# A change to a kernel

A Trainium2 kernel in raw Bass. Each change is traced through the code before it is run; then its result is given, and at the end why.

## The inputs

From the reference program:

~~~python
kernel_name = 'mk_xattn_ffn_d2_seqx_r4_b326c0'
~~~

The reference program's inputs, by name, type and shape:

~~~text
x: float32 [4, 1024, 256]
ctx_1024: float32 [4, 77, 256]
mask_BxS2_bk0: bool [4, 77]
mask_Bx1x1xS2_ff0: float32 [4, 1, 1, 77]
L0_xattn_Wq: float32 [256, 256]
L0_xattn_bq: float32 [256]
L0_xattn_Wk: float32 [256, 256]
L0_xattn_bk: float32 [256]
L0_xattn_Wv: float32 [256, 256]
L0_xattn_bv: float32 [256]
L0_xattn_Wo: float32 [256, 256]
L0_xattn_bo: float32 [256]
L0_ffn_W_r: float32 [256, 256]
L0_ffn_W_k: float32 [256, 256]
L0_ffn_W_v: float32 [256, 256]
L0_ffn_mu_r: float32 [256]
L0_ffn_mu_k: float32 [256]
L1_xattn_Wq: float32 [256, 1024]
L1_xattn_Wk: float32 [256, 1024]
L1_xattn_Wv: float32 [256, 1024]
L1_xattn_Wo: float32 [1024, 256]
L1_ffn_clip_x: float32 [1]
L1_ffn_clip_down: float32 [1]
L1_ffn_w_gate: float32 [704, 256]
L1_ffn_w_up: float32 [704, 256]
L1_ffn_w_down: float32 [256, 704]
~~~

## The kernel

This version passes the check below. Parts that the changes do not touch are left out, as marked.

~~~python
from contextlib import ExitStack
import concourse.bass as bass
from concourse import mybir
P = 128
F32 = mybir.dt.float32
BF16 = mybir.dt.bfloat16
F16 = mybir.dt.float16
I32 = mybir.dt.int32
U8 = mybir.dt.uint8
ALU = mybir.AluOpType
ACT = mybir.ActivationFunctionType
AX = mybir.AxisListType
RMAX = bass.bass_isa.ReduceOp.max
EPS = 1e-5
# ... lines 15 to 17 left out
ROUND = 1.5 * 2.0 ** 23
XN_SCALE = 2.0 ** 11
# ... lines 20 to 24 left out
def two_block_kernel(nc, x, ctx_in, keep_mask, add_mask, Wq0, bq0, Wk0, bk0, Wv0, bv0, Wo0, bo0,
# ... lines 26 to 28 left out
    L = ctx_in.shape[1]
    NC = D // P
    TB = S // P
    NT = B * TB
    HD = Wq1.shape[1]
    H = 16
# ... lines 35 to 37 left out
    KEYS = H * L
    NJ = -(-KEYS // P)
# ... lines 40 to 43 left out
    HG = [(0, 6), (6, 5), (11, 5)]
# ... lines 45 to 47 left out
    AG = [(0, 4), (4, 8), (8, NJ)]
# ... lines 49 to 52 left out
        done = [j for j in range(NJ) if chunk_pairs(j)[-1] == p]
        return done
    with ExitStack() as ctx:
        def sb(name, shape, dt=F32):
            return ctx.enter_context(nc.sbuf_tensor(name, shape, dt))
        def sem(name):
            return ctx.enter_context(nc.semaphore(name))
        x_sb = sb("x_sb", [P, NT, D])
        xn4 = sb("xn4", [P, NT, D])
# ... lines 62 to 68 stand in the diff
        sg = sb("sg", [P, NI])
        su = sb("su", [P, NI])
# ... lines 71 to 77 stand in the diff
            nonlocal o
            parts = [arena[:, o + e * n // 2:o + (e + 1) * n // 2].bitcast(F16) for e in range(2)]
            o += n
            return parts
        G1 = [g.rearrange("p (b c k) -> p b c k", b=B, c=NC) for g in pair(B * NC * KEYS)]
        VW1 = [w.rearrange("p (b j n) -> p b j n", b=B, j=NJ) for w in pair(B * NJ * D)]
        WqT1 = arena[:, o:o + NP * D].rearrange("p (q c) -> p q c", q=NP)
        o += NP * D
        Wk1s = arena[:, o:o + NC * HD].rearrange("p (c n) -> p c n", c=NC)
        o += NC * HD
        assert o <= NI * NT * P
        spare = xn4[:, :, :].rearrange("p t c -> p (t c)")
        o = 0
        Wv1s = spare[:, o:o + NC * HD].rearrange("p (c n) -> p c n", c=NC)
        o += NC * HD
        Wo1s = spare[:, o:o + NP * D].rearrange("p (q n) -> p q n", q=NP)
        o += NP * D
        VTz = spare[:, o:o + NP * SLOT].rearrange("p (q k) -> p q k", q=NP)
        o += NP * SLOT
        assert o <= NT * D
        cols = {}
        at = [0]
        def col(name, n=1):
            cols[name] = small[:, at[0]:at[0] + n]
            at[0] += n
            return cols[name]
        mur = col("mur", NC)
        muk = col("muk", NC)
# ... lines 106 to 120 stand in the diff
        mx3 = col("mx3", H)
        sum3 = col("sum3", H)
        rec3 = col("rec3", H)
        rec3s = col("rec3s", H)
        amax = col("amax", NT)
        amaxr = col("amaxr")
        amaxa = col("amaxa")
        isx = col("isx")
        sgx = col("sgx", NI)
# ... lines 130 to 132 left out
        hm1 = col("hm1")
        hma = col("hma")
        shs = col("shs")
        fq = col("fq", NI)
        wmx = col("wmx", 2)
        bounds = col("bounds", 5)
        boundsa = col("boundsa", 5)
        scales = col("scales", 2)
# ... lines 141 to 147 stand in the diff
        def wk(n, reset=None):
            if reset is not None:
                used[0] = reset
            r = work[:, used[0]:used[0] + n]
            used[0] += n
            assert used[0] <= 8704, used[0]
            return r
        WrT = wk(NC * D).rearrange("p (c n) -> p c n", c=NC)
# ... lines 156 to 165 left out
        xn1 = wk(D)
# ... lines 167 to 170 left out
        xn2 = wk(D)
# ... lines 172 to 181 left out
        def raw(n, dt=F32):
# ... lines 183 to 185 left out
            assert raw_at[0] <= B * NC * KEYS + B * NJ * D
# ... lines 187 to 216 left out
        ones3 = sb("ones3", [P, P], BF16)
        mask3 = sb("mask3", [P, B, L], BF16)
        used[0] = 0
        xn3 = wk(D)
        xT3 = [wk(D // 2).bitcast(F16).rearrange("p (c t) -> p c t", c=NC) for _ in range(2)]
        es = wk(KEYS)
        attn = wk(NJ * P)
        aTf = wk(NJ * P)
        aT = [wk(NJ * P // 2).bitcast(F16).rearrange("p (j t) -> p j t", j=NJ) for _ in range(2)]
# ... lines 226 to 232 left out
        hq = wk(NI * GW).rearrange("p (m t) -> p m t", m=NI)
        hu = wk(NI * GW // 2).bitcast(BF16).rearrange("p (m t) -> p m t", m=NI)
        hqb = wk(NI * GW // 2).bitcast(BF16).rearrange("p (m t) -> p m t", m=NI)
        yd = wk(GT * D).rearrange("p (t n) -> p t n", t=GT)
        yo = wk(GT * D).rearrange("p (t n) -> p t n", t=GT)
        def sems(*names):
            return {k: sem(k) for k in names}
        n0 = sems("w_attn0_loaded", "w_ffn0_loaded", "w_attn1_loaded", "w_ffn1_loaded", "small_loaded",
# ... lines 241 to 257 stand in the diff
                  "down_scaled", "out_ready", "out_stored")
        def wait(eng, s, v):
            if not isinstance(v, int) or v > 0:
                eng.wait_ge(s, v)
        def apart(eng):
            eng.sem_inc(n0["waits_held_apart"])
        units = []
        def weight_T(raw_w, dst):
            pieces = [(raw_w[:, r, c * P:(c + 1) * P], P, ident[:, :]) for c in range(NC) for r in range(NC)]
            units.append(("copy", pieces, dst.rearrange("p c n -> p (c n)"), P))
        weight_T(rWq0, WqT0)
        for c in range(NC):
            units.append(("copy", [(rctx[0:L, b, c * P:(c + 1) * P], L, ident[0:L, 0:L]) for b in range(B)],
# ... lines 271 to 274 left out
        units.append(("half", [(rWv[:, r, c * P:(c + 1) * P], P, ident[:, :]) for c in range(NC) for r in range(NC)],
                      WvT.rearrange("p c n -> p (c n)"), P))
        for q in range(0, NP, 2):
            pieces = [(rWq1[:, c, (q + e) * P:(q + e + 1) * P], P, ident[:, :]) for e in range(2) for c in range(NC)]
# ... lines 279 to 284 left out
        for q_, dst in ((gb, wgT), (ub, wuT)):
            for c in range(NC):
                units.append(("qT", [(q_[:, m, c * P:(c + 1) * P], P, identb[:, :]) for m in range(NI)],
                              dst[:, c, :], P))
        full = NI - 1
        units.append(("qT", [(db[:, c, m * P:(m + 1) * P], P, identb[:, :]) for m in range(4) for c in range(NC)],
                      wdT[:, 0:4, :].rearrange("p m n -> p (m n)"), P))
        units.append(("qT", [(db[:, c, 4 * P:5 * P], P, identb[:, :]) for c in range(NC)], wdT[:, 4, :], P))
        units.append(("qT", [(db[:, c, full * P:I], P, identb[:, :]) for c in range(NC)], wdT[0:IR, full, :], IR))
# ... lines 294 to 326 left out
        def tile(s):
            return x_sb[:, s, :]
        block = ctx.enter_context(nc.Block())
        @block.sync
        def _(sp):
            two = "(c p) n -> p c n"
            def load(dst, src, s):
                sp.dma_start(dst, src).then_inc(s, 16)
# ... lines 335 to 358 left out
            def store(g):
                sp.wait_ge(n4["out_ready"], g + 1)
                sp.dma_start(ov[:, bass.ds(g * GT, GT), :], yo).then_inc(n4["out_stored"], 16)
            with sp.Fori(0, NG) as g:
                store(g)
            sp.wait_ge(n4["out_stored"], 16 * NG)
        @block.gpsimd
        def _(pool):
# ... lines 367 to 389 stand in the diff
                    pool.wait_ge(n["relu_ready"], m + 1)
                    wait(pool, n["v_done"], m)
# ... lines 392 to 400 stand in the diff
                        wait(pool, n["xT2_ready"], j)
                    apart(pool)
                    if t:
                        carried = nc.gpsimd.tensor_copy(xT2[:, :, 0:1], xT2[:, :, P:P + 1])
                    else:
                        carried = nc.gpsimd.memset(xT2[:, :, 0:1], 0.0)
                    carried.then_inc(n["xT2_carried"], 1)
                    pool.wait_ge(n["xT2_carried"], j + 1)
                    pool.wait_ge(n["xT2_ready"], j + 1)
                    nc.gpsimd.tensor_tensor(dx, xT2[:, :, 1:P + 1], xT2[:, :, 0:P], ALU.subtract)\
                        .then_inc(n["shift_diff"], 1)
                if ffn:
                    pool.wait_ge(n["y2_ready"], m + 1)
                    nc.gpsimd.tensor_tensor(tile(m), tile(m), y2, ALU.add).then_inc(n["x_after_ffn0"], 1)
            pool.wait_ge(n0["bounds_found"], 6)
            nc.gpsimd.partition_all_reduce(boundsa, bounds, P, RMAX).then_inc(n0["bounds_shared"], 1)
            prologue_done(pool)
            run_steps(pool, step)
            pool.wait_ge(n1["vw_placed"], NP * B)
            pool.wait_ge(n1["x_after_ffn0"], NT)
            nc.gpsimd.memset(attn[:, KEYS:NJ * P], 0.0).then_inc(z, 1)
            pool.wait_ge(z, 4)
# ... lines 423 to 431 stand in the diff
                        pool.wait_ge(n["aT_high"], 3 * i + q + 1)
                        nc.gpsimd.tensor_tensor(aT[1][:, a:b_, :].rearrange("p j t -> p (j t)"),
                                                aTf[:, a * P:b_ * P],
                                                aT[0][:, a:b_, :].rearrange("p j t -> p (j t)"),
                                                ALU.subtract).then_inc(n["aT_ready"], 1)
                if soft:
                    wait(pool, n["attn3_transposed"], 3 * s)
                    pool.wait_ge(n["rec3_ready"], s + 1)
                    nc.gpsimd.tensor_tensor(attn[:, 0:KEYS].rearrange("p (h k) -> p h k", h=H),
                                            es.rearrange("p (h k) -> p h k", h=H),
                                            rec3s.unsqueeze(2).to_broadcast([P, H, L]),
                                            ALU.mult).then_inc(n["attn3_normalised"], 1)
# ... lines 444 to 448 left out
            def add_group(g):
                pool.wait_ge(n4["down_scaled"], 2 * g + 2)
                wait(pool, n4["out_stored"], 16 * g)
                nc.gpsimd.tensor_tensor(yo, yd, x_sb[:, bass.ds(g * GT, GT), :], ALU.add)\
# ... lines 453 to 457 left out
        def _(act):
            s = n0["small_loaded"]
            def load(dst, src):
                act.dma_start(dst, src, allow_slow_non_contiguous=True).then_inc(s, 16)
            for dst, src in ((mur, mu_r), (muk, mu_k), (bqc, bq0), (bkc, bk0), (bvc, bv0)):
                load(dst, src.rearrange("(c p) -> p c", p=P))
            load(boB, bo0.rearrange("(a n) -> a n", a=1).to_broadcast([P, D]))
            load(clipx, clip_x.rearrange("(a n) -> a n", a=1).to_broadcast([P, 1]))
            load(clipd, clip_down.rearrange("(a n) -> a n", a=1).to_broadcast([P, 1]))
            load(keep_u8, keep_mask.rearrange("b k -> (b k)").rearrange("(a n) -> a n", a=1).to_broadcast([P, B * L]))
            load(am3[0:3, :], add_mask.rearrange("b x y k -> (b x y k)").rearrange("(a n) -> a n", a=1)
                 .to_broadcast([3, B * L]))
            act.wait_ge(s, 160)
            for i, c in enumerate((clipx, clipd)):
                nc.scalar.activation(scr[:, i:i + 1], c, ACT.Exp, scale=-1.0).then_inc(n0["sigmoid_exps"], 1)
            def empty(u):
# ... lines 474 to 476 left out
                if kind == "copy":
                    _, pieces, dst, rows_ = units[u]
                    ins = nc.scalar.activation(dst, bank[0:rows_, 0:dst.shape[1]], ACT.Copy)
                elif kind == "qT":
                    _, pieces, dst, rows_ = units[u]
                    ins = nc.scalar.activation(dst, bank[0:rows_, :].bitcast(BF16)[:, 0:dst.shape[1]], ACT.Copy)
                else:
                    c = units[u][1]
                    dst, bias = (K0T, bkc) if kind == "K" else (V0T, bvc)
                    ins = nc.scalar.activation(dst[:, c, :], bank[:, 0:B * L], ACT.Identity, bias=bias[:, c:c + 1])
                ins.then_inc(n0["unit_out_scalar"], 1)
            for u in range(len(units)):
                if on_scalar[u]:
# ... lines 490 to 501 stand in the diff
                    nc.scalar.activation(kr, banks[1][:, 0:D], ACT.Relu).then_inc(n["relu_ready"], 1)
# ... lines 503 to 508 stand in the diff
                if mix:
                    act.wait_ge(n["xn2_transposed"], j + 1)
                    act.wait_ge(n["xT2_carried"], j + 1)
                    nc.scalar.activation(xT2[:, :, 1:P + 1], banks[3][:, 0:D].rearrange("p (c t) -> p c t", c=NC),
                                         ACT.Copy).then_inc(n["xT2_ready"], 1)
                if att:
                    act.wait_ge(n["probs0_transposed"], s + 1)
                    nc.scalar.activation(eT0[0:L, :], banks[4][0:L, 0:P], ACT.Copy).then_inc(n["eT0_ready"], 1)
                if ffn:
                    act.wait_ge(n["g_pair_done"], m + 1)
                    nc.scalar.activation(G1[0][:, pb, :, pp * PW:(pp + 1) * PW],
                                         banks[6][:, 0:NC * PW].rearrange("p (c k) -> p c k", c=NC),
                                         ACT.Copy, scale=scales[:, 0:1]).then_inc(n["g_high_placed"], 1)
                    act.wait_ge(n["vw_done"], m + 1)
                    js = chunks_after(pp)
                    nc.scalar.activation(VW1[0][:, pb, js[0]:js[-1] + 1, :],
                                         banks[7][:, 0:len(js) * D].rearrange("p (j n) -> p j n", n=D),
                                         ACT.Copy, scale=scales[:, 1:2]).then_inc(n["vw_high_placed"], 1)
            run_steps(act, step)
            def step3(s, ln3, soft, prod, tail):
                n, i = n3, s - 1
                def high(q):
                    act.wait_ge(n["attn3_transposed"], 3 * i + q + 1)
                    wait(act, n["attn3_out"], i)
                    a, b_ = AG[q]
# ... lines 534 to 545 stand in the diff
                if soft:
                    exps(0)
                if prod:
# ... lines 549 to 555 stand in the diff
                    nc.scalar.activation(xT3[0].rearrange("p c t -> p (c t)"), banks[3][:, 0:D], ACT.Copy,
                                         scale=XN_SCALE).then_inc(n["xT3_high"], 1)
            act.wait_ge(n1["x_after_ffn0"], NT)
            run_steps3(act, step3)
            def quantise(g):
                wait(act, n4["x_upper"], g)
                nc.scalar.activation(qf.rearrange("p (t c) -> p t c", t=GT), xn4[:, bass.ds(g * GT, GT), :],
                                     ACT.Copy, scale=isx, bias=ROUND).then_inc(n4["x_rounded"], 1)
            def place(g):
                act.wait_ge(n4["xq_transposed"], g + 1)
                nc.scalar.activation(xqT[:, :, bass.ds(g * GW, GW)],
                                     banks[0][:, :].bitcast(BF16).rearrange("p (c t) -> p c t", c=NC),
                                     ACT.Copy).then_inc(n4["xqT_ready"], 1)
            def silus(g):
                for m in range(NI):
                    act.wait_ge(n4["gate_done"], NI * g + m + 1)
                    wait(act, n4["h_ready"], NI * g + m - 1)
                    nc.scalar.activation(sil[:, m % 2, :], banks[1 + m % 2][:, :], ACT.Silu,
                                         scale=sgx[:, m:m + 1]).then_inc(n4["silu_ready"], 1)
# ... lines 575 to 586 left out
            def hquant(g):
                for e in range(2):
                    wait(act, n4["h_upper"], 2 * (g - 1) + e + 1)
                    for m in range(e * NI // 2, (e + 1) * NI // 2):
                        last = nc.scalar.activation(hq[:, m, :], hT[:, m, bass.ds(g * GW, GW)], ACT.Copy,
                                                    scale=fq[:, m:m + 1], bias=ROUND)
# ... lines 593 to 597 left out
        def _(dve):
# ... lines 599 to 610 left out
            v.tensor_scalar(maskneg, maskf, -1.0, -MASKED, ALU.add, ALU.mult).then_inc(ms, 1)
            for c in range(NC):
                v.tensor_copy(bqB[:, c, :], bqc[:, c:c + 1].to_broadcast([P, P])).then_inc(ms, 1)
            sg_ = n0["sigmoid_steps"]
            dve.wait_ge(n0["sigmoid_exps"], 2)
            v.tensor_scalar(sig127, scr, 1.0, None, ALU.add).then_inc(sg_, 1)
# ... lines 617 to 620 left out
            def empty(u):
# ... lines 622 to 624 left out
                if kind == "copy":
                    dst = units[u][2]
                    ins = v.tensor_copy(dst, bank[0:units[u][3], 0:dst.shape[1]])
                elif kind == "half":
                    dst = units[u][2]
                    ins = v.tensor_scalar(dst, bank[0:units[u][3], 0:dst.shape[1]], 0.5, None, ALU.mult)
# ... lines 631 to 634 left out
                elif kind == "row":
                    v.tensor_tensor(maskf, bank[:, 0:B * L], mask16, ALU.mult).then_inc(ms, 1)
                    dve.wait_ge(ms, 6)
                    ins = v.tensor_tensor(bias0.rearrange("p b k -> p (b k)"), maskf, maskneg, ALU.add)
                elif kind == "VW":
                    ins = v.tensor_tensor(VW0[0:L, units[u][1], :], bank[0:L, 0:D], boB[0:L, :], ALU.add)
# ... lines 641 to 651 left out
            for raw_w, chunks, scale, ints in ((gq, NI, sg, gb), (uq, NI, su, ub), (dq, NC, sd, db)):
                qchain(v.tensor_reduce(scale[:, :], raw_w, AX.X, ALU.max, apply_absolute_value=True))
                qchain(v.tensor_scalar(scale[:, :], scale[:, :], TINY, 1.0 / QMAX, ALU.max, ALU.mult))
                qchain(v.reciprocal(hmr[:, 0:chunks], scale[:, :]))
# ... lines 656 to 658 left out
                qchain(v.tensor_scalar(raw_w, raw_w, -QMAX - 1.0, ROUND, ALU.max, ALU.add))
                qchain(v.tensor_scalar(ints, raw_w, ROUND, None, ALU.subtract))
            for c in range(NC):
                qchain(v.tensor_copy(sdB[:, c, :], sd[:, c:c + 1].to_broadcast([P, P])))
# ... lines 663 to 670 left out
            for e, (w, r) in enumerate(((rWq1, P), (Wv1s, P), (Wk1s, P), (Wo1s, P), (rctx[0:L, :, :], L))):
                v.tensor_reduce(bounds[0:r, e:e + 1], w.rearrange("p a n -> p (a n)"), AX.X, ALU.max,
                                apply_absolute_value=True).then_inc(bf, 1)
            dve.wait_ge(n0["bounds_shared"], 1)
            sc = n0["scale_steps"]
            scn = [0]
            def schain(ins):
                scn[0] += 1
                ins.then_inc(sc, 1)
                dve.wait_ge(sc, scn[0])
# ... lines 681 to 687 left out
            schain(v.reciprocal(btmp, scales))
            schain(v.tensor_scalar(unscale[:, 0:1], btmp[:, 0:1], 1.0 / XN_SCALE, None, ALU.mult))
            schain(v.tensor_scalar(unscale[:, 1:2], btmp[:, 1:2], 1.0 / PROB_SCALE, None, ALU.mult))
            schain(v.tensor_scalar(mscale, scales[:, 0:1], XN_SCALE, None, ALU.mult))
            assert scn[0] == SCALE_STEPS
            a_ = n0["addmask_steps"]
            cnt = [0]
            def chain(ins):
# ... lines 696 to 702 stand in the diff
            for r in range(3):
                chain(v.tensor_copy(am3b[r][0:3, :], cur))
                if r < 2:
                    chain(v.tensor_tensor(am3p[r][0:3, :], cur, am3b[r][0:3, :], ALU.subtract))
                    cur = am3p[r][0:3, :]
            chain(v.tensor_scalar(am3r[0:3, :], am3b[0][0:3, :], ident[0:3, 0:1], None, ALU.mult))
            chain(v.scalar_tensor_tensor(am3p[2][0:3, :], am3b[1][0:3, :], ident[0:3, 1:2], am3r[0:3, :],
# ... lines 710 to 724 stand in the diff
                n, j, m = n1, s - 1, s - 2
# ... lines 726 to 736 stand in the diff
                                           banks[5][:, 0:L].unsqueeze(1).to_broadcast([P, 2, L]), float(DH) ** -0.5,
                                           halves.unsqueeze(2).to_broadcast([P, 2, L]),
                                           ALU.mult, ALU.mult)
                    v.tensor_tensor(VTz[:, pp, P:P + PW].rearrange("p (e k) -> p e k", e=2),
                                    banks[5][:, L:2 * L].unsqueeze(1).to_broadcast([P, 2, L]),
                                    halves.unsqueeze(2).to_broadcast([P, 2, L]), ALU.mult)\
                        .then_inc(n["kv_pair_placed"], 1)
                if att:
                    dve.wait_ge(n["scores0_done"], s + 1)
# ... lines 746 to 757 stand in the diff
                if mix:
                    dve.wait_ge(n["shift_diff"], j + 1)
                    wait(dve, n["r_done"], j)
                    for dst, mu in ((xr, mur), (xk, muk)):
                        for c in range(NC):
                            last = v.scalar_tensor_tensor(dst[:, c, :], dx[:, c, :], mu[:, c:c + 1], xT2[:, c, 0:P],
                                                          ALU.mult, ALU.add)
                    last.then_inc(n["mixed_ready"], 1)
                if ffn:
# ... lines 767 to 769 left out
                    v.scalar_tensor_tensor(y2, th, 1.0, banks[1][:, D:2 * D], ALU.add, ALU.mult)\
                        .then_inc(n["y2_ready"], 1)
                if ffn:
                    dve.wait_ge(n["g_high_placed"], m + 1)
                    g_at = (slice(None), pb, slice(None), slice(pp * PW, (pp + 1) * PW))
                    v.scalar_tensor_tensor(G1[1][g_at], banks[6][:, 0:NC * PW].rearrange("p (c k) -> p c k", c=NC),
                                           scales[:, 0:1], G1[0][g_at], ALU.mult, ALU.subtract)\
# ... lines 777 to 780 left out
                    v.scalar_tensor_tensor(VW1[1][w_at], banks[7][:, 0:len(js) * D].rearrange("p (j n) -> p j n", n=D),
                                           scales[:, 1:2], VW1[0][w_at], ALU.mult, ALU.subtract)\
                        .then_inc(n["vw_placed"], 1)
                if att:
                    dve.wait_ge(n["attn0_done"], s + 1)
                    dve.wait_ge(n["rec0_ready"], s + 1)
                    v.scalar_tensor_tensor(tile(s), banks[4][:, P:P + D], rec0, tile(s), ALU.mult, ALU.add)\
                        .then_inc(n["x_after_attn0"], 1)
# ... lines 789 to 804 stand in the diff
                    dve.wait_ge(n["exp3_done"], 3 * s + q + 1)
# ... lines 806 to 841 stand in the diff
                    v.scalar_tensor_tensor(xT3[1].rearrange("p c t -> p (c t)"), banks[3][:, 0:D], XN_SCALE,
                                           xT3[0].rearrange("p c t -> p (c t)"), ALU.mult, ALU.subtract)\
                        .then_inc(n["xT3_ready"], 1)
            dve.wait_ge(n1["x_after_ffn0"], NT)
            run_steps3(dve, step3)
            n = n4
            dve.wait_ge(n3["absmax_ready"], NT)
            v.tensor_reduce(amaxr, amax, AX.X, ALU.max).then_inc(n["xmax_steps"], 1)
# ... lines 850 to 856 left out
            def quantise(g):
                dve.wait_ge(n["x_rounded"], g + 1)
                v.tensor_scalar(qu, qf, ROUND, QMAX, ALU.subtract, ALU.min).then_inc(n["x_upper"], 1)
# ... lines 860 to 863 left out
            def hidden(g):
# ... lines 865 to 871 left out
                v.tensor_reduce(hmxv[:, g, :], hT[:, :, bass.ds(g * GW, GW)], AX.X, ALU.max,
# ... lines 873 to 881 left out
            v.tensor_reduce(hmr, hmx.rearrange("p (g m) -> p m g", g=NG), AX.X, ALU.max).then_inc(n["hmax_steps"], 1)
# ... lines 883 to 885 left out
            v.tensor_reduce(hm1, hmr, AX.X, ALU.max).then_inc(n["hmax_steps"], 1)
# ... lines 887 to 894 left out
            def quantise_h(g):
                for e in range(2):
                    half = slice(e * NI // 2, (e + 1) * NI // 2)
                    dve.wait_ge(n["h_rounded"], 2 * g + e + 1)
                    v.tensor_scalar(hu[:, half, :], hq[:, half, :], ROUND, QMAX, ALU.subtract, ALU.min)\
# ... lines 900 to 904 left out
            def scale_down(g):
                wait(dve, n["out_ready"], g)
                for e in range(2):
                    dve.wait_ge(n["down_done"], 2 * g + e + 1)
                    v.tensor_tensor(yd[:, 2 * e:2 * e + 2, :], banks[e][:, :].rearrange("p (t n) -> p t n", t=2),
                                    sdrow[:, :].unsqueeze(1).to_broadcast([P, 2, D]), ALU.mult)\
                        .then_inc(n["down_scaled"], 1)
            quantise_h(0)
            quantise_h(1)
            scale_down(0)
            with dve.Fori(1, NG - 1) as g:
                quantise_h(g + 1)
                scale_down(g)
            scale_down(NG - 1)
        @block.tensor
# ... lines 920 to 926 stand in the diff
                bank = banks[u % 8]
                if u in LOADED:
                    pe.wait_ge(LOADED[u], 64)
                if u >= 8:
                    pe.wait_ge(*emptied(u - 8))
                if kind in ("copy", "half", "qT"):
                    if kind == "qT":
                        pe.wait_ge(n0["w_quantised"], 1)
                    at_ = 0
                    view = bank[:, :].bitcast(BF16) if kind == "qT" else bank[:, :]
                    for src, w, idn in unit[1]:
                        last = nc.tensor.transpose(view[0:src.shape[1], at_:at_ + w], src, idn)
# ... lines 939 to 962 left out
                else:
                    for c in range(NC):
                        last = mm(bank[:, c * P:(c + 1) * P], sdB[:, c, :], ident[:, :], True, True)
# ... lines 966 to 968 left out
            def step(s, t, ln1, att, mix, ffn, pb, pp):
                n, j, m = n1, s - 1, s - 2
                if att:
                    pe.wait_ge(n["xn1_ready"], s + 1)
                    wait(pe, n["scores0_biased"], s)
                    for c in range(NC):
                        last = nc.tensor.transpose(banks[0][:, c * P:(c + 1) * P], xn1[:, c * P:(c + 1) * P], ident[:, :])
                    last.then_inc(n["xn1_transposed"], 1)
# ... lines 977 to 1006 left out
                if mix:
                    pe.wait_ge(n["xn2_ready"], j + 1)
                    wait(pe, n["xT2_ready"], j)
                    for c in range(NC):
                        last = nc.tensor.transpose(banks[3][:, c * P:(c + 1) * P], xn2[:, c * P:(c + 1) * P], ident[:, :])
                    last.then_inc(n["xn2_transposed"], 1)
                if att:
                    pe.wait_ge(n["probs0_ready"], s + 1)
                    wait(pe, n["x_after_attn0"], s)
                    nc.tensor.transpose(banks[4][0:L, 0:P], t0e, ident[:, :]).then_inc(n["probs0_transposed"], 1)
# ... lines 1017 to 1029 left out
                if att:
                    pe.wait_ge(n["eT0_ready"], s + 1)
                    mm(banks[4][:, P:P + D], eT0[0:L, :], VW0[0:L, batch(s), :], True, True)\
                        .then_inc(n["attn0_done"], 1)
            run_steps(pe, step)
            pe.wait_ge(n1["g_pair_placed"], NP * B)
            pe.wait_ge(n1["vw_placed"], NP * B)
            pe.wait_ge(n0["pads_zeroed"], 4)
            def step3(s, ln3, soft, prod, tail):
# ... lines 1039 to 1045 stand in the diff
                            mm(o_, xT3[l][:, c, :], G1[r][:, batch(s), c, h0 * L:(h0 + nh) * L],
                               c == 0 and l + r == 0, False)
                    mm(o_.rearrange("p (h k) -> p h k", h=nh), ones3[:, :],
                       mask3[:, bass.ds(batch(s), 1), :].to_broadcast([P, nh, L]), False, True)\
                        .then_inc(n["scores3_done"], 1)
                if soft:
                    pe.wait_ge(n["xT3_ready"], s + 1)
                    scores(0)
                if prod:
                    pe.wait_ge(n["attn3_normalised"], i + 1)
                    for q, (a, b_) in enumerate(AG):
                        wait(pe, n["aT_high"], 3 * (i - 1) + q + 1)
                        for jj in range(a, b_):
                            last = nc.tensor.transpose(banks[ABANK[q]][:, (jj - a) * P:(jj - a + 1) * P],
                                                       attn[:, jj * P:(jj + 1) * P], ident[:, :])
                        last.then_inc(n["attn3_transposed"], 1)
                if soft:
                    scores(1)
                    scores(2)
                if ln3:
                    pe.wait_ge(n["xn3_ready"], s + 2)
                    wait(pe, n["xT3_ready"], s + 1)
                    for c in range(NC):
                        last = nc.tensor.transpose(banks[3][:, c * P:(c + 1) * P], xn3[:, c * P:(c + 1) * P], ident[:, :])
                    last.then_inc(n["xn3_transposed"], 1)
                if prod:
                    wait(pe, n["x_after_attn3"], i)
                    for q, (a, b_) in enumerate(AG):
                        pe.wait_ge(n["aT_ready"], 3 * i + q + 1)
                        for jj in range(a, b_):
                            for l, r in ((0, 0), (0, 1), (1, 0)):
                                last = mm(banks[6][:, 0:D], aT[l][:, jj, :], VW1[r][:, batch(i), jj, :],
# ... lines 1078 to 1081 left out
            def transposes(g):
# ... lines 1083 to 1085 left out
                for c in range(NC):
                    for t in range(GT):
                        a = (c * GT + t) * P
                        last = nc.tensor.transpose(v_[:, a:a + P], qb[:, t, c * P:(c + 1) * P], identb[:, :])
# ... lines 1090 to 1144 left out
~~~

## The check

Each version is built for the chip and then run in the instruction-level simulator with its race detector on. The run must end, and the outputs must be finite and agree with the reference within bounds. A version can fail by a data race, a semaphore race, a deadlock, NaN or inf, wrong values, a read of memory that it has not written, or a refusal by the build. The simulator fills memory that was never written with NaN and refuses most reads of bytes that still belong to an earlier tile. The race detector takes semaphore waits and drains, with what follows from them, as order. Queue order serves between TensorE's matmuls and transposes, except in the row-tile case below; on another engine it does not order a compute instruction's write after an earlier compute instruction's read, whatever the distance. It also counts as data races, when nothing orders them, two engines on one PSUM bank and 32-partition quadrant, reads included; two matmuls from different row tiles of one tiling mode into one bank and quadrant; and two Pool instructions in which different Q7 cores both read or both write the same 16 partitions, the cores being counted from each operand's start partition. A wait on an engine's compute instruction covers its earlier compute instructions. Most reads of SBUF or PSUM bytes last written under another tensor's name are refused, padding included.

## Change 1, to the kernel above

~~~diff
--- before.py
+++ after.py
@@ -62,7 +62,6 @@
         arena = sb("arena", [P, NI * NT * P])
         ident = sb("ident", [P, P])
         identb = sb("identb", [P, P], BF16)
-        identh = sb("identh", [P, P], F16)
         wgT = sb("wgT", [P, NC, NI * P], BF16)
         wuT = sb("wuT", [P, NC, NI * P], BF16)
         wdT = sb("wdT", [P, NI, D], BF16)
@@ -71,7 +70,7 @@
         sd = sb("sd", [P, NC])
         sdrow = sb("sdrow", [P, D])
         work = sb("work", [P, 8704])
-        small = sb("small", [P, 256])
+        small = sb("small", [P, 288])
         hT = arena[:, :].rearrange("p (m t) -> p m t", m=NI)
         o = 0
         def pair(n):
@@ -106,15 +105,15 @@
         bqc = col("bqc", NC)
         bkc = col("bkc", NC)
         bvc = col("bvc", NC)
-        neghalf = col("neghalf")
         clipx = col("clipx")
         clipd = col("clipd")
         sig127 = col("sig127", 2)
         scr = col("scr", 2)
         st1, st2, st3, st4 = (col(f"st{i}", 6) for i in range(4))
         mv1, mv2, mv3, mv4 = (col(f"mv{i}", 2) for i in range(4))
-        ve1, ve2, ve3, ve4 = (col(f"ve{i}") for i in range(4))
         rs1, rs2, rs3, rs4 = (col(f"rs{i}") for i in range(4))
+        nm1, nm2, nm3, nm4 = (col(f"nm{i}") for i in range(4))
+        nmb = col("nmb", HG[2][1])
         nmax0 = col("nmax0")
         sum0 = col("sum0")
         rec0 = col("rec0")
@@ -141,7 +140,7 @@
         unscale = col("unscale", 2)
         btmp = col("btmp", 2)
         mscale = col("mscale")
-        assert at[0] <= 256
+        assert at[0] <= 288
         hmxv = hmx.rearrange("p (g m) -> p g m", g=NG)
         banks = [ctx.enter_context(nc.psum_tensor(f"bank{i}", [P, 512], F32)) for i in range(8)]
         used = [0]
@@ -241,17 +240,17 @@
                   "x_first_loaded", "x_rest_loaded", "constants_made", "pads_zeroed", "mask_steps", "masks_ready",
                   "unit_filled", "unit_out_scalar", "unit_out_vector", "addmask_steps", "addmask_ready",
                   "quant_steps", "w_quantised", "bounds_found", "bounds_shared", "scale_steps", "sigmoid_steps", "sigmoid_exps", "waits_held_apart", "halves_made", "rows_zeroed")
-        n1 = sems("ln1_stats", "ln1_moments", "ln1_var_eps", "ln1_rstd", "xn1_ready", "xn1_transposed",
+        n1 = sems("ln1_stats", "ln1_moments", "ln1_rstd", "ln1_offset", "xn1_ready", "xn1_transposed",
                   "xT1_ready", "scores0_done", "scores0_biased", "max0_ready", "probs0_ready", "rec0_ready",
                   "probs0_transposed", "eT0_ready", "attn0_done", "x_after_attn0",
-                  "ln2_stats", "ln2_moments", "ln2_var_eps", "ln2_rstd", "xn2_ready", "xn2_transposed",
+                  "ln2_stats", "ln2_moments", "ln2_rstd", "ln2_offset", "xn2_ready", "xn2_transposed",
                   "xT2_carried", "xT2_ready", "shift_diff", "mixed_ready", "r_done", "k_done", "tanh_ready",
                   "relu_ready", "k_squared", "v_done", "y2_ready", "x_after_ffn0",
                   "kv_pair_done", "kv_pair_placed", "g_pair_done", "g_high_placed", "g_pair_placed", "vw_done", "vw_high_placed", "vw_placed")
-        n3 = sems("ln3_stats", "ln3_moments", "ln3_var_eps", "ln3_rstd", "xn3_ready", "xn3_transposed",
-                  "xT3_high", "xT3_ready", "scores3_done", "max3_ready", "scores3_shifted", "exp3_done", "sum3_ready",
+        n3 = sems("ln3_stats", "ln3_moments", "ln3_rstd", "ln3_offset", "xn3_ready", "xn3_transposed",
+                  "xT3_high", "xT3_ready", "scores3_done", "max3_ready", "bias3_ready", "scores3_shifted", "exp3_done", "sum3_ready",
                   "rec3_unscaled", "rec3_ready", "attn3_normalised", "attn3_transposed", "aT_high", "aT_ready", "attn3_out", "x_after_attn3",
-                  "ln4_stats", "ln4_moments", "ln4_var_eps", "ln4_rstd", "xn4_ready", "absmax_ready")
+                  "ln4_stats", "ln4_moments", "ln4_rstd", "ln4_offset", "xn4_ready", "absmax_ready")
         n4 = sems("xmax_steps", "xmax_shared", "x_scale_steps", "x_rounded", "x_upper", "x_quantised", "xq_transposed",
                   "xqT_ready", "gate_done", "up_done", "silu_ready", "h_ready", "hmax_ready", "hmax_steps",
                   "hmax_shared", "h_scale_steps", "h_rounded", "h_upper", "h_quantised", "down_done",
@@ -367,23 +366,24 @@
             c0 = n0["constants_made"]
             nc.gpsimd.memset(ident[:, :], 0.0).then_inc(c0, 1)
             nc.gpsimd.memset(identb[:, :], 0.0).then_inc(c0, 1)
-            nc.gpsimd.memset(identh[:, :], 0.0).then_inc(c0, 1)
             nc.gpsimd.memset(ones3[:, :], 1.0).then_inc(c0, 1)
-            nc.gpsimd.memset(neghalf, -0.5).then_inc(c0, 1)
-            pool.wait_ge(c0, 5)
-            for m in (ident, identb, identh):
+            pool.wait_ge(c0, 3)
+            for m in (ident, identb):
                 nc.gpsimd.affine_select(out=m[:, :], in_=m[:, :], compare_op=ALU.not_equal, fill=1.0,
                                         base=0, pattern=[[-1, P]], channel_multiplier=1).then_inc(c0, 1)
             z = n0["pads_zeroed"]
             nc.gpsimd.memset(mask3[:, :, :], 0.0).then_inc(z, 1)
             nc.gpsimd.memset(VTz, 0.0).then_inc(z, 1)
             nc.gpsimd.memset(xT2[:, :, 0:1], 0.0).then_inc(z, 1)
-            def rstd(n, tag, i, mv, ve, rs):
+            def rstd(n, tag, i, mv, rs, nm, ready):
                 pool.wait_ge(n[tag + "_moments"], i + 1)
+                wait(pool, n[ready], i)
                 apart(pool)
-                nc.gpsimd.tensor_scalar(ve, mv[:, 1:2], EPS, None, ALU.add).then_inc(n[tag + "_var_eps"], 1)
-                pool.wait_ge(n[tag + "_var_eps"], i + 1)
-                nc.gpsimd.tensor_tensor(rs, ve, neghalf, ALU.pow).then_inc(n[tag + "_rstd"], 1)
+                nc.gpsimd.tensor_scalar(rs, mv[:, 1:2], EPS, -0.5, ALU.add, ALU.pow).then_inc(n[tag + "_rstd"], 1)
+                pool.wait_ge(n[tag + "_rstd"], i + 1)
+                apart(pool)
+                nc.gpsimd.tensor_scalar(nm, mv[:, 0:1], rs, -1.0, ALU.mult, ALU.mult)\
+                    .then_inc(n[tag + "_offset"], 1)
             def step(s, t, ln1, att, mix, ffn, pb, pp):
                 n, j, m = n1, s - 1, s - 2
                 if ffn:
@@ -392,9 +392,9 @@
                     nc.gpsimd.tensor_tensor(k2.rearrange("p c t -> p (c t)"), kr, kr, ALU.mult)\
                         .then_inc(n["k_squared"], 1)
                 if mix:
-                    rstd(n, "ln2", j, mv2, ve2, rs2)
+                    rstd(n, "ln2", j, mv2, rs2, nm2, "xn2_ready")
                 if ln1:
-                    rstd(n, "ln1", s + 1, mv1, ve1, rs1)
+                    rstd(n, "ln1", s + 1, mv1, rs1, nm1, "xn1_ready")
                 if mix:
                     wait(pool, n["mixed_ready"], j)
                     if t:
@@ -423,9 +423,9 @@
             def step3(s, ln3, soft, prod, tail):
                 n, i = n3, s - 1
                 if ln3:
-                    rstd(n, "ln3", s + 1, mv3, ve3, rs3)
+                    rstd(n, "ln3", s + 1, mv3, rs3, nm3, "xn3_ready")
                 if tail:
-                    rstd(n, "ln4", s - 2, mv4, ve4, rs4)
+                    rstd(n, "ln4", s - 2, mv4, rs4, nm4, "xn4_ready")
                 if prod:
                     wait(pool, n["attn3_out"], i)
                     for q, (a, b_) in enumerate(AG):
@@ -490,12 +490,19 @@
                     empty(u)
             prologue_done(act)
             act.wait_ge(n0["scale_steps"], SCALE_STEPS)
+            def normalise(n, tag, i, rs, nm, dst, ready):
+                act.wait_ge(n[tag + "_offset"], i + 1)
+                apart(act)
+                nc.scalar.activation(dst, tile(i), ACT.Identity, scale=rs, bias=nm).then_inc(n[ready], 1)
             def step(s, t, ln1, att, mix, ffn, pb, pp):
                 n, j, m = n1, s - 1, s - 2
                 if att:
                     act.wait_ge(n["xn1_transposed"], s + 1)
                     nc.scalar.activation(xT1.rearrange("p c t -> p (c t)"), banks[0][:, 0:D], ACT.Copy)\
                         .then_inc(n["xT1_ready"], 1)
+                if mix:
+                    wait(act, n["xn2_transposed"], j)
+                    normalise(n, "ln2", j, rs2, nm2, xn2, "xn2_ready")
                 if ffn:
                     act.wait_ge(n["k_done"], m + 1)
                     wait(act, n["k_squared"], m)
@@ -503,6 +510,9 @@
                     act.wait_ge(n["r_done"], m + 1)
                     wait(act, n["y2_ready"], m)
                     nc.scalar.activation(th, banks[2][:, 0:D], ACT.Tanh, scale=0.5).then_inc(n["tanh_ready"], 1)
+                if ln1:
+                    wait(act, n["xn1_transposed"], s + 1)
+                    normalise(n, "ln1", s + 1, rs1, nm1, xn1, "xn1_ready")
                 if att:
                     act.wait_ge(n["max0_ready"], s + 1)
                     nc.scalar.activation(t0e, t0, ACT.Exp, bias=nmax0, accum_out=sum0).then_inc(n["probs0_ready"], 1)
@@ -534,12 +544,27 @@
                     wait(act, n["aT_ready"], 3 * (i - 1) + q + 1)
                     src = banks[ABANK[q]][:, 0:(b_ - a) * P]
                     nc.scalar.activation(aTf[:, a * P:b_ * P], src, ACT.Copy)
-                    nc.scalar.activation(aT[0][:, a:b_, :].rearrange("p j t -> p (j t)"), src, ACT.Copy)                        .then_inc(n["aT_high"], 1)
+                    nc.scalar.activation(aT[0][:, a:b_, :].rearrange("p j t -> p (j t)"), src, ACT.Copy)\
+                        .then_inc(n["aT_high"], 1)
                 def exps(q):
                     h0, nh = HG[q]
-                    act.wait_ge(n["scores3_shifted"], 3 * s + q + 1)
+                    act.wait_ge(n["scores3_shifted"], 2 * s + q + 1)
                     part = es[:, h0 * L:(h0 + nh) * L]
                     nc.scalar.activation(part, part, ACT.Exp, scale=unscale[:, 0:1]).then_inc(n["exp3_done"], 1)
+                def last_heads():
+                    h0, nh = HG[2]
+                    act.wait_ge(n["max3_ready"], 3 * s + 3)
+                    act.wait_ge(n["bias3_ready"], s + 1)
+                    wait(act, n["attn3_normalised"], s)
+                    wait(act, n["rec3_unscaled"], s)
+                    for h in range(h0, h0 + nh):
+                        last = nc.scalar.activation(es[:, h * L:(h + 1) * L], banks[2][:, (h - h0) * L:(h - h0 + 1) * L],
+                                                    ACT.Exp, scale=unscale[:, 0:1], bias=nmb[:, h - h0:h - h0 + 1],
+                                                    accum_out=sum3[:, h:h + 1])
+                    last.then_inc(n["exp3_done"], 1)
+                if ln3:
+                    wait(act, n["xn3_transposed"], s + 1)
+                    normalise(n, "ln3", s + 1, rs3, nm3, xn3, "xn3_ready")
                 if prod:
                     high(0)
                     high(1)
@@ -549,7 +574,10 @@
                     high(2)
                 if soft:
                     exps(1)
-                    exps(2)
+                if tail:
+                    normalise(n, "ln4", s - 2, rs4, nm4, xn4[:, s - 2, :], "xn4_ready")
+                if soft:
+                    last_heads()
                 if ln3:
                     act.wait_ge(n["xn3_transposed"], s + 2)
                     wait(act, n["scores3_done"], 3 * s + 3)
@@ -696,7 +724,7 @@
                 cnt[0] += 1
                 ins.then_inc(a_, 1)
                 dve.wait_ge(a_, cnt[0])
-            dve.wait_ge(n0["constants_made"], 8)
+            dve.wait_ge(n0["constants_made"], 5)
             dve.wait_ge(n0["pads_zeroed"], 1)
             cur = am3[0:3, :]
             chain(v.tensor_scalar(cur, cur, LOWEST, mscale[0:3, :], ALU.max, ALU.mult))
@@ -710,15 +738,13 @@
                                          ALU.mult, ALU.add))
             chain(v.scalar_tensor_tensor(mask3[0:3, :, :].rearrange("p b k -> p (b k)"), am3b[2][0:3, :],
                                          ident[0:3, 2:3], am3p[2][0:3, :], ALU.mult, ALU.add))
-            def stats(n, tag, i, st, mv):
+            def stats(n, tag, i, st):
                 v.bn_stats(st, tile(i)).then_inc(n[tag + "_stats"], 1)
+            def moments(n, tag, i, st, mv):
                 dve.wait_ge(n[tag + "_stats"], i + 1)
-                wait(dve, n[tag + "_rstd"], i)
+                wait(dve, n[tag + "_offset"], i)
                 apart(dve)
                 v.bn_aggr(mv, st).then_inc(n[tag + "_moments"], 1)
-            def normalise(n, tag, i, mv, rs, dst, ready):
-                dve.wait_ge(n[tag + "_rstd"], i + 1)
-                v.tensor_scalar(dst, tile(i), mv[:, 0:1], rs, ALU.subtract, ALU.mult).then_inc(n[ready], 1)
             prologue_done(dve)
             dve.wait_ge(n0["x_first_loaded"], 16)
             def step(s, t, ln1, att, mix, ffn, pb, pp):
@@ -726,11 +752,15 @@
                 if ln1:
                     if not isinstance(s, int) or s + 1 >= TB:
                         dve.wait_ge(n0["x_rest_loaded"], 48)
-                    stats(n, "ln1", s + 1, st1, mv1)
+                    stats(n, "ln1", s + 1, st1)
                 if mix:
                     dve.wait_ge(n["x_after_attn0"], j + 1)
                     apart(dve)
-                    stats(n, "ln2", j, st2, mv2)
+                    stats(n, "ln2", j, st2)
+                if ln1:
+                    moments(n, "ln1", s + 1, st1, mv1)
+                if mix:
+                    moments(n, "ln2", j, st2, mv2)
                 if ffn:
                     dve.wait_ge(n["kv_pair_done"], m + 1)
                     v.scalar_tensor_tensor(KTz[:, pp, :].rearrange("p (e k) -> p e k", e=2),
@@ -746,12 +776,6 @@
                     v.tensor_tensor(t0, banks[0][:, 0:L], bias0[:, batch(s), :], ALU.add).then_inc(n["scores0_biased"], 1)
                     dve.wait_ge(n["scores0_biased"], s + 1)
                     v.tensor_reduce(nmax0, t0, AX.X, ALU.max, negate=True).then_inc(n["max0_ready"], 1)
-                if mix:
-                    wait(dve, n["xn2_transposed"], j)
-                    normalise(n, "ln2", j, mv2, rs2, xn2, "xn2_ready")
-                if ln1:
-                    wait(dve, n["xn1_transposed"], s + 1)
-                    normalise(n, "ln1", s + 1, mv1, rs1, xn1, "xn1_ready")
                 if att:
                     dve.wait_ge(n["probs0_ready"], s + 1)
                     v.reciprocal(rec0, sum0).then_inc(n["rec0_ready"], 1)
@@ -789,16 +813,18 @@
             run_steps(dve, step)
             def step3(s, ln3, soft, prod, tail):
                 n, i = n3, s - 2
+                def largest(q):
+                    h0, nh = HG[q]
+                    dve.wait_ge(n["scores3_done"], 3 * s + q + 1)
+                    v.tensor_reduce(mx3[:, h0:h0 + nh], banks[q][:, 0:nh * L].rearrange("p (h k) -> p h k", h=nh),
+                                    AX.X, ALU.max).then_inc(n["max3_ready"], 1)
                 def shift(q):
                     h0, nh = HG[q]
-                    dve.wait_ge(n["scores3_done"], 3 * s + q + 1)
-                    sc = banks[q][:, 0:nh * L].rearrange("p (h k) -> p h k", h=nh)
-                    mx = mx3[:, h0:h0 + nh]
-                    v.tensor_reduce(mx, sc, AX.X, ALU.max).then_inc(n["max3_ready"], 1)
                     wait(dve, n["attn3_normalised"], s)
                     dve.wait_ge(n["max3_ready"], 3 * s + q + 1)
-                    v.tensor_tensor(es[:, h0 * L:(h0 + nh) * L].rearrange("p (h k) -> p h k", h=nh), sc,
-                                    mx.unsqueeze(2).to_broadcast([P, nh, L]), ALU.subtract)\
+                    v.tensor_tensor(es[:, h0 * L:(h0 + nh) * L].rearrange("p (h k) -> p h k", h=nh),
+                                    banks[q][:, 0:nh * L].rearrange("p (h k) -> p h k", h=nh),
+                                    mx3[:, h0:h0 + nh].unsqueeze(2).to_broadcast([P, nh, L]), ALU.subtract)\
                         .then_inc(n["scores3_shifted"], 1)
                 def sums(q):
                     h0, nh = HG[q]
@@ -806,36 +832,45 @@
                     v.tensor_reduce(sum3[:, h0:h0 + nh], es[:, h0 * L:(h0 + nh) * L]
                                     .rearrange("p (h k) -> p h k", h=nh), AX.X, ALU.add).then_inc(n["sum3_ready"], 1)
                 if ln3:
-                    stats(n, "ln3", s + 1, st3, mv3)
+                    stats(n, "ln3", s + 1, st3)
                 if tail:
                     dve.wait_ge(n["attn3_out"], i + 1)
                     v.scalar_tensor_tensor(tile(i), banks[6][:, 0:D], unscale[:, 1:2], tile(i), ALU.mult, ALU.add)\
                         .then_inc(n["x_after_attn3"], 1)
+                if ln3:
+                    moments(n, "ln3", s + 1, st3, mv3)
+                if soft:
+                    largest(0)
+                if tail:
                     dve.wait_ge(n["x_after_attn3"], i + 1)
                     apart(dve)
-                    stats(n, "ln4", i, st4, mv4)
+                    stats(n, "ln4", i, st4)
                 if soft:
                     shift(0)
-                if ln3:
-                    wait(dve, n["xn3_transposed"], s + 1)
-                    normalise(n, "ln3", s + 1, mv3, rs3, xn3, "xn3_ready")
+                if tail:
+                    moments(n, "ln4", i, st4, mv4)
+                if soft:
+                    largest(1)
                 if soft:
                     shift(1)
-                if tail:
-                    normalise(n, "ln4", i, mv4, rs4, xn4[:, i, :], "xn4_ready")
-                if soft:
-                    shift(2)
                     sums(0)
+                    largest(2)
+                    wait(dve, n["exp3_done"], 3 * s)
+                    dve.wait_ge(n["max3_ready"], 3 * s + 3)
+                    h0, nh = HG[2]
+                    v.tensor_scalar(nmb, mx3[:, h0:h0 + nh], unscale[:, 0:1], -1.0, ALU.mult, ALU.mult)\
+                        .then_inc(n["bias3_ready"], 1)
                     sums(1)
                 if tail:
                     dve.wait_ge(n["xn4_ready"], i + 1)
                     v.tensor_reduce(amax[:, bass.ds(i, 1)], xn4[:, i, :], AX.X, ALU.max,
                                     apply_absolute_value=True).then_inc(n["absmax_ready"], 1)
                 if soft:
-                    sums(2)
-                    dve.wait_ge(n["sum3_ready"], 3 * s + 3)
+                    dve.wait_ge(n["exp3_done"], 3 * s + 3)
+                    dve.wait_ge(n["sum3_ready"], 2 * s + 2)
                     v.reciprocal(rec3, sum3).then_inc(n["rec3_unscaled"], 1)
                     dve.wait_ge(n["rec3_unscaled"], s + 1)
+                    wait(dve, n["attn3_normalised"], s)
                     v.tensor_scalar(rec3s, rec3, PROB_SCALE, None, ALU.mult).then_inc(n["rec3_ready"], 1)
                 if ln3:
                     dve.wait_ge(n["xT3_high"], s + 2)
@@ -920,7 +955,7 @@
         def _(pe):
             def mm(o_, l, r, start, stop):
                 return nc.tensor.matmul(o_, l, r, start=start, stop=stop)
-            pe.wait_ge(n0["constants_made"], 8)
+            pe.wait_ge(n0["constants_made"], 5)
             pe.wait_ge(n0["w_attn0_loaded"], 80)
             for u, unit in enumerate(units):
                 kind = unit[0]
@@ -1039,7 +1074,10 @@
                 n, i = n3, s - 1
                 def scores(q):
                     h0, nh = HG[q]
-                    wait(pe, n["scores3_shifted"], 3 * (s - 1) + q + 1)
+                    if q < 2:
+                        wait(pe, n["scores3_shifted"], 2 * (s - 1) + q + 1)
+                    else:
+                        wait(pe, n["exp3_done"], 3 * s)
                     o_ = banks[q][:, 0:nh * L]
                     for c in range(NC):
                         for l, r in ((0, 0), (0, 1), (1, 0)):
~~~

### Trace

1. Hunks in order.
- `identh` is removed; `small` grows from 256 to 288 columns, with its assert.
- `neghalf` and `ve1..4` go; `nm1..4` and `nmb` (5 columns) arrive.
- Semaphores: `*_var_eps` becomes `*_offset`; `bias3_ready` is new.
- Pool: constants count 8 to 5; `rstd` becomes two `tensor_scalar` instructions.
- Act: `normalise` moves here for ln1 to ln4; `exps(2)` becomes `last_heads` (bank 2, `nmb`, `sum3`).
- Vector: `stats` splits into `stats` and `moments`; `shift` splits into `largest` and `shift`; `nmb` is made; `sums(2)` goes.
- PE: waits of 5; `scores(2)` waits on `exp3_done`.

2. Constants. Pool increments `c0` by three memsets, then two `affine_select`: 3 + 2 = 5. The DVE and PE waits both become 5. `pool.wait_ge(c0, 3)` needs all three memsets. Any other reader of the old 8 or of `identh` would be in omitted lines; every printed transpose uses `ident` or `identb`.

3. Space. `identh` frees 256 bytes per partition and `small` adds 128. Columns: minus 1, minus 4, plus 4, plus 5 gives 4 more, under an assert raised by 32.

4. Pool `rstd`. `tensor_scalar(rs, mv[:,1:2], EPS, -0.5, ALU.add, ALU.pow)` reads SBUF only. `pow` was already used on this engine. The second instruction, `nm = mv[:,0:1] * rs * -1`, reads `rs` after `wait_ge(rstd, i+1)`, then mixes a [P,1] scalar with an immediate. Result: -mean*rstd, and `Identity(scale*x+bias)` gives (x-mean)*rstd, the old value.

5. Overwrites of `rs`/`nm`. Use i writes after `wait(pool, n[ready], i)`, with `ready` incremented by the ACT normalise of i-1. `ready` >= i means normalise i-1 complete, so WAR is closed. `mv`: `moments` i waits `offset` >= i, so both Pool readers of i-1 are complete. `st`: `bn_stats` i+1 overwrites `st` read by `bn_aggr` i. What orders them on DVE? For ln1 step s, `stats(s+1)` follows `moments(s)` of the previous step. Between them DVE waits `xn1`-dependent results: in the previous step's att part, `scores0_done`, `probs0_ready` and `attn0_done` for s-1. Question: is `moments(s)` completion waited on by DVE before `stats(s+1)`?

6. Follow it. In the old code DVE waited `rstd` i+1 in `normalise`, in the same step, which covered `bn_aggr`. That wait is removed with the block. In ln1, step s-1 runs `moments(ln1, s)`, then (att) `scores0_done` of s-1, `probs0_ready` s, `attn0_done` s. ACT issues normalise(ln1, s) in step s-1 before the `Exp` that gives `probs0_ready` s, and a wait on an engine's compute instruction covers its earlier compute instructions. Normalise(s) awaited `offset` s+1, which awaited `moments` s+1. So `probs0_ready` >= s carries the `bn_aggr`, and DVE waits it in `if att`. Order is closed when att holds. A step with ln1 but no att is the first one, s = -1 if ln1 there is step index -1: `moments(0)`, then step 0's `stats(1)`. No att, mix or ffn work is there by the names.

7. The first trip, s = -1. DVE: `stats(ln1, 0)`, then `moments(0)`: `wait_ge(ln1_stats, 1)`, `bn_aggr` reads `st1`. Next s = 0: `if ln1` calls `stats(ln1, 1)`, whose `bn_stats` writes `st1`. Between them no printed wait on `ln1_moments`, `ln1_rstd` or `xn1_ready` on DVE; the only printed wait, `x_rest_loaded` 48, comes only if s + 1 >= TB and concerns loads. The old code closed this step with `dve.wait_ge(ln1_rstd, 1)`. The write after read on `st1` is therefore unordered, provided that `run_steps`, left out, begins with such an ln1-only step. It must: att at s reads `xn1_ready` s+1, and ln1 in step s makes item s+1, so item 0 needs a step s = -1. In step 0, `wait(dve, ln1_offset, 1)` in `moments(1)` comes after `stats(1)`, too late.

8. Is this a race for the checker? On another engine than TensorE, queue order does not order a write after an earlier read, whatever the distance. The Trainium skill's VectorE page states that the DRAIN is no data-visibility fence, though it describes the next op starting after the pipe empties. Could the drain instruction count? None is issued in the printed lines. `apart(dve)` is a `sem_inc`, which is sequencer-only and orders nothing. So `bn_aggr(mv1, st1)` of item 0 and `bn_stats(st1, tile(1))` of item 1 look unordered.

9. The same question for ln2. `moments(ln2, j)` in step s, then `stats(ln2, j+1)` in step s+1 after `x_after_attn0` j+2. DVE's `probs0_ready` wait in step s: ACT's normalise(ln2, j) precedes the `Exp`, so when att holds it covers. At the last trip att is absent and no later stats exist. Closed.

10. ln3. First trip s = -1: `moments(ln3, 0)`, then DVE `wait_ge(xT3_high, s+2 = 1)`. `xT3_high` comes from ACT after `xn3_transposed` 1, from `xn3_ready` 1, from `offset` 1. Closed every step by that line. ln4: `wait_ge(xn4_ready, i+1)` in the same step closes it. Only ln1's opening step lacks a partner.

11. `last_heads`. `nmb` = -max*unscale; `exp(unscale*s + nmb)` equals the old exponent. `bias3_ready` orders `nmb`; its rewrite waits `exp3_done` 3*s, covering the five earlier `Exp`. `sum3` columns 11 to 15 are rewritten after `rec3_unscaled` s, the reciprocal. Bank 2: ACT reads after `max3_ready` 3s+3, so DVE's read is complete; PE's next `scores(2)` waits `exp3_done` 3*s, which covers both. Counts: three `exp3_done` per step and two `scores3_shifted`, two `sum3_ready`; the waits 2s+q+1, 2s+2 and 3s+3 match.

12. Banks 0 and 1: PE waits `scores3_shifted` 2(s-1)+q+1, after DVE's reads. `mx3` of chunk q is rewritten next step after the previous `shift`'s read: at q = 0, `largest(0)` waits `scores3_done` 3s+1, from a PE wait on that `shift`. `mx3` chunk 2: `nmb`'s read precedes `exp3_done` 3s, awaited by PE. `rec3s`: `wait(attn3_normalised, s)` closes.

13. Deadlock. ln1: DVE `moments`, Pool `rstd`, ACT normalise awaiting `xn1_transposed` s+1, from PE's att start. ACT then gives `Exp`. ACT's ffn waits come between, on `k_done` and `r_done` of earlier items. ln3 step: ACT's ln4 normalise follows `exps(1)`; Pool's ln4 `rstd` precedes its prod work, and awaits DVE `moments(ln4)`, which follows `shift(0)` with `attn3_normalised` s, produced in Pool's prior step. No cycle shows.

14. Weighing. The arithmetic, counts, banks and space hold. The one fault met is the removed DVE wait on `ln1_rstd`: in the opening steps `bn_stats` for item 1 overwrites `st1` with nothing printed ordering it after `bn_aggr` for item 0. The hidden `run_steps` could place a wait between, but nothing printed suggests one. A data race is the forecast, met at the second step.

Verdict before the run: it fails with a data race (chance of passing: 30 in 100).

### Result

The version was refused by the build.

~~~text
AssertionError: tensor_scalar on nc.gpsimd: op0=add and op1=pow must each be one of bypass, add, subtract, mult, max, min, is_equal, is_gt, is_ge, is_le, is_lt, the Pool engine's TENSOR_SCALAR op set (neuron-cc: NCC_IXCG966 "Instruction engine check failed (Pool)"; a bit-vector op pair is a Vector-engine-only form there, NCC_IBIR766). not_equal and the bit-vector ops run on nc.vector.tensor_scalar; divide, pow, mod and abs_max on neither engine's tensor_scalar
  line 418, in _: run_steps(pool, step)
  line 311, in run_steps: step(s, (s - 1) % TB, s + 1 < NT, s >= 0, s >= 1, s >= 2, 0, max(s - 2, 0))
  line 397, in step: rstd(n, "ln1", s + 1, mv1, rs1, nm1, "xn1_ready")
  line 382, in rstd: nc.gpsimd.tensor_scalar(rs, mv[:, 1:2], EPS, -0.5, ALU.add, ALU.pow).then_inc(n[tag + "_rstd"], 1)
~~~

## Trying a fix

The build refuses line 382, `tensor_scalar(rs, mv[:, 1:2], EPS, -0.5, ALU.add, ALU.pow)` on Pool: `pow` is outside its TENSOR_SCALAR ops. The earlier kernel used `tensor_tensor` for it; change 1 fused the two and removed `neghalf`. The repair restores that form in place in `rs`, with two `_rstd` increments per item, and constants count 4 + 2 = 6. The other new Pool `tensor_scalar` uses only `mult`. Two hidden faults are mended too. Step 7's `st1` overwrite needs `ln1_moments` s + 1. In step s = 2, ACT awaits `ln2_offset` 2 before issuing Relu 1, while Pool awaits `relu_ready` 1 before its ln2 `rstd`: a deadlock. Moving both Pool `rstd` calls ahead of the squaring breaks it, since they need only earlier steps and DVE's early moments, and ACT keeps its order.

~~~diff
--- before.py
+++ after.py
@@ -106,4 +106,5 @@
         bkc = col("bkc", NC)
         bvc = col("bvc", NC)
+        neghalf = col("neghalf")
         clipx = col("clipx")
         clipd = col("clipd")
@@ -368,5 +369,6 @@
             nc.gpsimd.memset(identb[:, :], 0.0).then_inc(c0, 1)
             nc.gpsimd.memset(ones3[:, :], 1.0).then_inc(c0, 1)
-            pool.wait_ge(c0, 3)
+            nc.gpsimd.memset(neghalf, -0.5).then_inc(c0, 1)
+            pool.wait_ge(c0, 4)
             for m in (ident, identb):
                 nc.gpsimd.affine_select(out=m[:, :], in_=m[:, :], compare_op=ALU.not_equal, fill=1.0,
@@ -380,6 +382,8 @@
                 wait(pool, n[ready], i)
                 apart(pool)
-                nc.gpsimd.tensor_scalar(rs, mv[:, 1:2], EPS, -0.5, ALU.add, ALU.pow).then_inc(n[tag + "_rstd"], 1)
-                pool.wait_ge(n[tag + "_rstd"], i + 1)
+                nc.gpsimd.tensor_scalar(rs, mv[:, 1:2], EPS, None, ALU.add).then_inc(n[tag + "_rstd"], 1)
+                pool.wait_ge(n[tag + "_rstd"], 2 * i + 1)
+                nc.gpsimd.tensor_tensor(rs, rs, neghalf, ALU.pow).then_inc(n[tag + "_rstd"], 1)
+                pool.wait_ge(n[tag + "_rstd"], 2 * i + 2)
                 apart(pool)
                 nc.gpsimd.tensor_scalar(nm, mv[:, 0:1], rs, -1.0, ALU.mult, ALU.mult)\
@@ -387,4 +391,8 @@
             def step(s, t, ln1, att, mix, ffn, pb, pp):
                 n, j, m = n1, s - 1, s - 2
+                if mix:
+                    rstd(n, "ln2", j, mv2, rs2, nm2, "xn2_ready")
+                if ln1:
+                    rstd(n, "ln1", s + 1, mv1, rs1, nm1, "xn1_ready")
                 if ffn:
                     pool.wait_ge(n["relu_ready"], m + 1)
@@ -392,8 +400,4 @@
                     nc.gpsimd.tensor_tensor(k2.rearrange("p c t -> p (c t)"), kr, kr, ALU.mult)\
                         .then_inc(n["k_squared"], 1)
-                if mix:
-                    rstd(n, "ln2", j, mv2, rs2, nm2, "xn2_ready")
-                if ln1:
-                    rstd(n, "ln1", s + 1, mv1, rs1, nm1, "xn1_ready")
                 if mix:
                     wait(pool, n["mixed_ready"], j)
@@ -725,5 +729,5 @@
                 ins.then_inc(a_, 1)
                 dve.wait_ge(a_, cnt[0])
-            dve.wait_ge(n0["constants_made"], 5)
+            dve.wait_ge(n0["constants_made"], 6)
             dve.wait_ge(n0["pads_zeroed"], 1)
             cur = am3[0:3, :]
@@ -753,4 +757,5 @@
                     if not isinstance(s, int) or s + 1 >= TB:
                         dve.wait_ge(n0["x_rest_loaded"], 48)
+                    wait(dve, n["ln1_moments"], s + 1)
                     stats(n, "ln1", s + 1, st1)
                 if mix:
@@ -956,5 +961,5 @@
             def mm(o_, l, r, start, stop):
                 return nc.tensor.matmul(o_, l, r, start=start, stop=stop)
-            pe.wait_ge(n0["constants_made"], 5)
+            pe.wait_ge(n0["constants_made"], 6)
             pe.wait_ge(n0["w_attn0_loaded"], 80)
             for u, unit in enumerate(units):
~~~

Pool returns to two forms it accepted before, and its wait for 4 constants orders `neghalf`. The in-place `rs` is safe because `ready` guards its rewrite, and only Pool waits on `_rstd`. The column total rises by one, within 288. The new DVE wait orders `st1`, and the moved `rstd` calls let ACT reach Relu. The main risk is an ordering fault that rests on left-out PE or vector lines, so passing is likelier than not. Chance of passing: 73 in 100.

The patched version passed the check.

The run confirms that the build accepts the split power, and the check ends without a race or a deadlock; the patched version was not run on a chip. The patch cures the refusal and gives up the fused Pool instruction. The `ln1_moments` wait and the moved `rstd` calls were not tested alone. By step 6, `probs0_ready` already gives that wait's order after the opening steps. The squaring now queues behind both `rstd` calls.

## Why change 1 failed

An op is legal on Pool per instruction: each of the two ops of a `tensor_scalar` must be in that instruction's own set, which the build's message lists. Before the change the power was a `tensor_tensor`, with the add kept apart, and built. The message also rules out `pow` in the Vector engine's `tensor_scalar`, so moving the fused line there would not have built either.

On a chip. The build refuses this version, so no program exists and nothing reaches a chip.

The trace in hindsight. Step 4 went wrong. It says "`pow` was already used on this engine" and lets that stand for the new form. The printed code hinted at the difference: a whole column `neghalf` was filled with -0.5 to feed a `tensor_tensor`, although an immediate would have been shorter.

Steps 5 to 8 found a separate fault in `st1`. The refusal came first, so no run tested it alone; the `s >= 0` for att in the traceback fits the opening step that step 7 inferred. The patched version orders it with a wait on `ln1_moments`.

Step 13 is false where it says "No cycle shows". It set Pool's `rstd` against the prior step's results and did not follow Pool's wait for `relu_ready` in the same step, which comes first in `if ffn:`. The Scalar engine reaches that `Relu` only after its ln2 `normalise`, which needs the `rstd`. By the printed code the version would have deadlocked at s = 2 had it built and had the `st1` race not ended the run first. Step 14 named the possible race as the one fault met because steps 4 and 13 had passed over the other two.

To carry over. When a change writes a Pool `tensor_scalar`, by fusing two instructions or otherwise, check each of `op0` and `op1` against that instruction's own op set on that engine. An op that built there as `tensor_tensor` shows nothing about `tensor_scalar`.
